# A change to a kernel

A Trainium2 kernel in raw Bass. Each change is traced through the code before it is run; then its result is given, and at the end why.

## The inputs

From the reference program:

~~~python
kernel_name = 'mk_adaln_attn_ffn_d1_seqx_r4_5e171e'
~~~

The reference program's inputs, by name, type and shape:

~~~text
x: float32 [64, 64, 512]
itok_B_1_198: int32 [64]
itok_Bx257_0_4111: int32 [64, 257]
itok_B_37_3939: int32 [64]
L0_cond_weights: float32 [200, 64, 64]
L0_attn_A_log: float32 [512, 16]
L0_attn_D: float32 [512]
L0_attn_x_proj_w: float32 [160, 512]
L0_attn_dt_proj_w: float32 [512, 128]
L0_attn_dt_proj_b: float32 [512]
L0_cond2_Wq: float32 [512, 512]
L0_cond2_Wk: float32 [256, 512]
L0_cond2_Wv: float32 [256, 512]
L0_cond2_Wo: float32 [512, 512]
L0_cond2_q_norm_scale: float32 [64]
L0_cond2_k_norm_scale: float32 [64]
L0_cond2_k_blocks: float32 [4112, 4, 16, 64]
L0_cond2_v_blocks: float32 [4112, 4, 16, 64]
L0_ffn_w_r: float32 [512]
L0_ffn_b_r: float32 []
L0_ffn_w1: float32 [512, 2048]
L0_ffn_b1: float32 [2048]
L0_ffn_w2: float32 [2048, 512]
L0_ffn_b2: float32 [512]
~~~

## The kernel

This version passes the check below. Parts that the changes do not touch are left out, as marked.

~~~python
from contextlib import ExitStack
import numpy as np
import concourse.bass as bass
from concourse import mybir
F32 = mybir.dt.float32
I32 = mybir.dt.int32
ALU = mybir.AluOpType
ACT = mybir.ActivationFunctionType
AX = mybir.AxisListType
P = 128
B, T, D = 64, 64, 512
NTOK = B * T
NCH = D // P
NST = 16
TILE = 512
NT = NTOK // TILE
GRP = 128
NG = NTOK // GRP
H, G, HD = 8, 4, 64
HALF = HD // 2
BLOCK, WINDOW, NBLK = 16, 256, 257
NROW = B // 4 * NBLK * BLOCK
QW = H * HD + H
KV = 2 * G * HD
SCALE = 256.0 ** -0.5
EPS = 1e-6
SUB = 256
RING = 5
NSLOT = 21
# ... lines 30 to 33 left out
NKEY = NSLOT * BLOCK
# ... lines 35 to 40 left out
NWC = NWS // 2
# ... lines 42 to 44 left out
DF = 4 * D
# ... lines 46 to 56 left out
def constants(sheet):
    out, at = [], 0
# ... lines 59 to 65 left out
def early_tiles(early):
    dist, q_0, rope_0 = (early[0][:, a:z] for a, z in ((0, NKEY), (NKEY, NKEY + QW), (NKEY + QW, NKEY + QW + HD)))
    q_scale, q_1, rope_1 = (early[1][:, a:z] for a, z in
                            ((0, 2 * HD), (2 * HD, 2 * HD + QW), (2 * HD + QW, 3 * HD + QW)))
    return (q_scale.rearrange("p (a d) -> p a d", a=2), dist, [q_0, q_1],
            [x.rearrange("p (a f) -> p a f", a=2) for x in (rope_0, rope_1)])
def scan_block(nc, A, S, W, out):
    with ExitStack() as ctx:
        def sb(name, shape, dt=F32):
            return ctx.enter_context(nc.sbuf_tensor(name, shape, dt))
        def sem(name):
            return ctx.enter_context(nc.semaphore(name))
        psum = ctx.enter_context(nc.psum_tensor("scan_psum", [P, 8, 512], F32))
        decay = [psum[:, 2 * i:2 * i + 2, :].rearrange("p b t -> p (b t)") for i in range(2)]
# ... lines 80 to 86 stand in the diff
        neg_a = sb("neg_a", [P, NCH * NST])
        sheet = sb("sheet", [P, NSHEET])
        tau0, tok0, off_in, win_at, own_at, dt_bias, skip_d, a_log, inv, k_scale = constants(sheet)
        w_x = sb("w_x", [P, NCH, 160])
        w_dt = sb("w_dt", [P, D])
        w_qkv = sb("w_qkv", [P, NCH, 1024])
        at = 2 * NCH * TILE
        bc = [kv_at[:, at:at + 2 * NST * SUB].rearrange("p (n k t) -> p n k t", n=NST, k=2),
# ... lines 95 to 98 left out
        x1 = [early[1][:].rearrange("p (c t) -> p c t", c=NCH), sb("x1_1", [P, NCH, SUB])]
        hid = sb("hid", [P, RING, 4, SUB])
        x1_rows = sb("x1_rows", [P, 2, D])
        f_wo, f_w1 = sb("f_wo", [P, NCH, P]), sb("f_w1", [P, NCH, SUB])
# ... lines 103 to 108 left out
        sp_a = [sb(f"sp_a{i}", [P, NCH, GRP]) for i in range(2)]
        qg = [sb(f"qg{i}", [P, QW]) for i in range(2)]
        kvg = [sb(f"kvg{i}", [P, KV]) for i in range(2)]
# ... lines 112 to 117 left out
        k_rs = sb("k_rs", [P, G])
# ... lines 119 to 121 left out
        one_ks = sb("one_ks", [P, 2, HD])
        ints, numbers = sb("ints", [P, NINT], I32), sb("numbers", [P, NINT])
        part, cond_f, len_f, lens_f = (numbers[:, a:z] for a, z in ((0, 1), (1, 1 + NG), (1 + NG, 1 + 2 * NG), (1 + 2 * NG, NINT)))
        lens_i = ints[:, 1 + 2 * NG:NINT]
        pos_f = sb("pos_f", [P, NG])
        w_idx = sb("w_idx", [P, NG], I32)
# ... lines 128 to 142 stand in the diff
        def lay(buf, at, *shape):
            n = int(np.prod(shape))
            view = buf[:, at:at + n]
            if len(shape) == 3:
                view = view.rearrange("p (a b c) -> p a b c", b=shape[1], c=shape[2])
            elif len(shape) == 2:
# ... lines 149 to 185 left out
        st_q = [sem(f"st_q{i}") for i in range(2)]
        st_kv = [sem(f"st_kv{i}") for i in range(2)]
        st_rope = sem("st_rope")
        pe_u, pe_x, pe_z, pe_res = sem("pe_u"), sem("pe_x"), sem("pe_z"), sem("pe_res")
        pe_hc, pe_kv, pe_q = sem("pe_hc"), sem("pe_kv"), sem("pe_q")
        act_u, act_dr, act_sp = sem("act_u"), sem("act_dr"), sem("act_sp")
        act_exp, act_y, act_kv, act_q = sem("act_exp"), sem("act_y"), sem("act_kv"), sem("act_q")
        dve_du, dve_dbu, dve_h = sem("dve_du"), sem("dve_dbu"), sem("dve_h")
# ... lines 194 to 198 left out
        pe_turn, act_x1 = sem("pe_turn"), sem("act_x1")
        ld_wo, ld_fw, pe_fold, act_fold = sem("ld_wo"), sem("ld_fw"), sem("pe_fold"), sem("act_fold")
        st_w, st_r = sem("st_w"), sem("st_r")
        pe_last, act_lc, act_lr = sem("pe_last"), sem("act_lc"), sem("act_lr")
        dve_ls, dve_lk = sem("dve_ls"), sem("dve_lk")
        C_AT = 11
        C_FOUND = C_AT + 3 + 2
        C_BEATS = C_FOUND + NWC
# ... lines 207 to 218 stand in the diff
            return 1 <= n <= NROUTE
        block = ctx.enter_context(nc.Block(no_gpsimd_drain=True))
        class Parts:
            def __init__(self, t, q):
# ... lines 223 to 225 left out
                self.scan = within(0, 4 * NT - 1)
                self.next_scan = within(-1, 4 * NT - 2)
                self.after_scan = within(1, 4 * NT)
# ... lines 229 to 244 left out
        def _(sp):
# ... lines 246 to 292 left out
            def quarter(t, h, q, parts):
# ... lines 294 to 315 left out
                    store_rows(s - 1, 0)
                    store_rows(s - 1, 1)
# ... lines 318 to 324 stand in the diff
                    if s < 4 * NT:
                        wait(sp, pool_k, 5 * (g + 1))
                        sp.dma_start(S["kv_new"][bass.ds(g * GRP, GRP), :], kvg[p][:]).then_inc(st_kv[p], 16)
                if isinstance(t, int) and t == 0 and q == 2:
                    sp.wait_ge(c_a, 5)
                    sp.dma_start(S["cos"], cos[:]).then_inc(st_rope, 16)
                    sp.dma_start(S["sin"], sin[:]).then_inc(st_rope, 16)
                if isinstance(t, int) and t == NT and q < 2:
# ... lines 333 to 346 stand in the diff
                if k == 0:
                    sp.wait_ge(pe_res, NCH * (2 * NT - 1))
                    sp.dma_start(dist, A["dist"]).then_inc(a_const, 16)
                else:
                    sp.wait_ge(pe_q, NG - 2)
                    sp.wait_ge(pe_kv, NG - 2)
                    for i in range(2):
                        sp.dma_start(q_scale[:, i, :], A["q_scale2"][i].partition_broadcast(P)).then_inc(a_const, 16)
                sp.wait_ge(st_q[k], 16)
                sp.dma_start(q_in[k], S["q"][k * GRP:k * GRP + GRP, :]).then_inc(ld_q[k], 16)
                sp.dma_start(rope[k][:, 0, :], S["cos"][:, k * HALF:k * HALF + HALF]).then_inc(ld_q[k], 16)
                sp.dma_start(rope[k][:, 1, :], S["sin"][:, k * HALF:k * HALF + HALF]).then_inc(ld_q[k], 16)
            for dst, src, landed in ((ints, A["ints"], s_ints), (sheet, A["sheet"], s_sheet),
# ... lines 360 to 362 left out
                sp.dma_start(dst[:], src).then_inc(landed, 16)
# ... lines 364 to 495 left out
                    pool.indirect_dma_start(kv_tile(kv_at, b)[:, c, :], None, S["kv_new"],
                                            bass.IndirectOffsetOnAxis(ap=idx_new[:, c, b:b + 1], axis=0),
                                            bounds_check=NTOK - 1, oob_is_err=False).then_inc(ld_kv[b], 16)
# ... lines 499 to 522 left out
        def _(act):
# ... lines 524 to 527 left out
            def weight_blocks(g):
# ... lines 529 to 531 left out
                for b in range(2):
                    rows = slice(64 * b, 64 * b + 64)
                    nc.scalar.copy(w_pair[p][rows, HD * b:HD * b + HD], w_rows[p][rows, :]).then_inc(wpair_ok, 1)
            def take_u(g):
                i, at = place(g)
# ... lines 537 to 547 left out
            def add_bias(g):
                i, at = place(g)
# ... lines 550 to 565 left out
            def first_softplus(hf):
                done, at = (act_sph, act_sp)[hf], slice(2 * hf, 2 * hf + 2)
# ... lines 568 to 583 left out
            def quarter(t, h, q, parts):
                s = 4 * t + q
                def exps(k):
# ... lines 587 to 595 left out
                    wait(act, dve_h, e - 1)
                    at = SUB * (q // 2)
# ... lines 598 to 604 left out
                def sums(t, q, last):
                    c, b = 2 * (q % 2) + last, q // 2
                    act.wait_ge(pe_hc, 8 * (4 * t + q) + 4 * last + 4)
                    if 4 * t + q > 1:
                        act.wait_ge(st_x1[last], 16 * (4 * t + q))
                    nc.scalar.copy(x1_rows[:, :, P * c:P * c + P],
                                   y[c % 2][:, 0:SUB].rearrange("p (g d) -> p g d", g=2)).then_inc(act_y, 1)
                def take_x1(t, q, last):
                    c, b = 2 * (q % 2) + last, q // 2
                    act.wait_ge(pe_turn, 2 * (4 * t + q) + last + 1)
                    if c == 0:
                        wait(act, pe_kv, 4 * t + 2 * b - 2)
                    nc.scalar.copy(x1[b][:, c, :], y[c % 2][:, 0:SUB]).then_inc(act_x1, 1)
                def take_product(n):
                    act.wait_ge(pe_fold, folds(n) + 1)
                    wait(act, st_w, 16 * n)
                    nc.scalar.copy(f_out[:], y[0][:, SUB:2 * SUB]).then_inc(act_fold, 1)
                def take_route(n):
                    act.wait_ge(pe_fold, folds(n))
                    wait(act, st_r, 16 * (n - 1))
                    nc.scalar.copy(r_out[0:1, :], y[1][0:1, SUB:SUB + P]).then_inc(act_fold, 1)
                def take_q():
                    g, p = s - 2, q % 2
                    act.wait_ge(pe_q, g + 1)
                    wait(act, st_q[p], 16 * (g // 2))
                    wait(act, act_ss, 12 * (g - 1))
                    nc.scalar.copy(qg[p][:, 0:D], pro).then_inc(act_q, 1)
                def take_kv():
                    g, p = s - 3, (q + 1) % 2
                    act.wait_ge(pe_kv, g + 1)
                    wait(act, st_kv[p], 16 * (g // 2))
# ... lines 636 to 638 left out
                    nc.scalar.copy(k_raw[:].rearrange("p g d -> p (g d)"), pro[:, 0:G * HD]).then_inc(act_kv, 1)
                def query_squares(g, p, heads):
                    act.wait_ge(act_q, g + 1)
                    wait(act, act_rs, 3 * g)
                    for i in heads:
                        nc.scalar.activation(sq[:, G + i, :], qg[p][:, HD * i:HD * i + HD], ACT.Square,
                                             accum_out=n_ss[:, G + i:G + i + 1]).then_inc(act_ss, 1)
# ... lines 646 to 650 left out
                def key_rms():
                    g = s - 3
                    act.wait_ge(act_ss, 12 * (g + 1) if s < 4 * NT else 12 * g + H)
# ... lines 654 to 659 left out
                    nc.scalar.activation(n_r0[:], n_ln[:], ACT.Exp, scale=-0.5).then_inc(act_rs, 1)
                if isinstance(t, int) and t == NT:
# ... lines 662 to 676 stand in the diff
                        exps(k)
                    if s == 0 and k == 1:
# ... lines 679 to 738 left out
                        cosines(k == 6)
                    if k == (4 if s == 4 * NT - 1 else 7) and parts.third:
# ... lines 741 to 766 stand in the diff
                act.wait_ge(act_lr, 3 * n + 1)
                nc.scalar.activation(last_ln[n][:, 0:w], last_mh[n][:, 0:w], ACT.Ln, scale=-2.0).then_inc(act_lr, 1)
                act.wait_ge(act_lr, 3 * n + 2)
                nc.scalar.activation(last_r0[n][:, 0:w], last_ln[n][:, 0:w], ACT.Exp, scale=-0.5).then_inc(act_lr, 1)
# ... lines 771 to 789 left out
        def _(dve):
            done = [0]
            def link(ins):
                done[0] += 1
                ins.then_inc(c_dve, 1)
                dve.wait_ge(c_dve, done[0])
# ... lines 796 to 879 left out
            def times_b(t, h, q, k):
# ... lines 881 to 887 left out
                wait(dve, pe_hc, e + 1 - RING)
                nc.vector.tensor_tensor(hid[:, e % RING, :, :], du[:, c % 2, :].unsqueeze(1).to_broadcast([P, 4, SUB]),
                                        bc[q // 2][:, 4 * j:4 * j + 4, 0, :], ALU.mult).then_inc(dve_dbu, 1)
            def prepare(t, h, q):
                if t == q == 0:
                    dve.wait_ge(pool_dh, 2)
                elif q % 2 == 0:
                    dve.wait_ge(pool_dl, 4 * t + q + 2)
                elif t == 0 and q == 1:
                    dve.wait_ge(pool_dl, 2)
                wait(dve, dve_dbu, 8 * (4 * t + q))
# ... lines 899 to 938 stand in the diff
                for k in range(8):
                    if k == 7 and parts.next_scan:
                        prepare(*after)
                    if k < 7 and parts.scan:
                        times_b(t, h, q, k + 1)
                    if parts.scan:
# ... lines 945 to 948 left out
                        nc.vector.tensor_tensor_scan(states, decay[k % 2], states, 0.0, ALU.mult, ALU.add
                                                     ).then_inc(dve_h, 1)
# ... lines 951 to 972 left out
        def _(pe):
# ... lines 974 to 992 left out
            def take_last():
                pe.wait_ge(c_idx, C_PLACED)
                pe.wait_ge(act_z, 2)
                for n in range(SC * NWC):
                    j, c = n // NWC, n % NWC
                    mm = nc.tensor.matmul(y[1][0:KC, 0:NKC * B], placed[:, c, j, :],
                                          match[:, c, :].rearrange("p (c j b) -> p j c b", c=NKC, j=SC)[:, j, :, :],
                                          start=(n == 0), stop=(n == SC * NWC - 1))
                mm.then_inc(c_pe, 1)
# ... lines 1002 to 1014 left out
            def project_x(g):
# ... lines 1016 to 1018 left out
                at = GRP * (g % 4)
# ... lines 1020 to 1032 left out
            def quarter(t, h, q, parts):
                s = 4 * t + q
                def project_qkv(j, i):
                    g, b = s - 2, (q // 2 + 1) % 2
                    if j == 0 and i == 0:
                        pe.wait_ge(act_x1, NCH * (2 * t + q // 2))
                        pe.wait_ge(act_z, min(s + 5, NG))
# ... lines 1040 to 1044 left out
                    at = GRP * (q % 2)
                    mm = nc.tensor.matmul(pro, x1[b][:, j, at:at + GRP], w_qkv[:, j, D * i:D * i + D],
                                          start=(j == 0), stop=(j == NCH - 1))
                    if j == NCH - 1:
                        mm.then_inc((pe_q, pe_kv)[i], 1)
                def turn_x1(t, q, last):
                    c, n = 2 * (q % 2) + last, 2 * (4 * t + q) + last
                    pe.wait_ge(act_y, n + 1)
# ... lines 1053 to 1077 stand in the diff
                        pe.wait_ge(ld_fw, 16 * (s // NCH + 1))
                    mm = nc.tensor.matmul(y[0][:, SUB:2 * SUB], f_wo[:, k, :], f_w1[:, k, :], start=False,
                                          stop=(k == NCH - 1), skip_group_check=True)
                    if k == NCH - 1:
                        mm.then_inc(pe_fold, 1)
                def route():
                    pe.wait_ge(ld_wo, 16 * (s + 1))
                    for k in range(NCH):
                        mm = nc.tensor.matmul(y[1][:, SUB:SUB + P], w_r[:, k:k + 1].to_broadcast([P, P]), f_wo[:, k, :],
# ... lines 1087 to 1097 stand in the diff
                        turn_x1(*((t, q - 1) if q else (t - 1, 3)), 1)
                    if k == 5 and parts.scan:
# ... lines 1100 to 1105 stand in the diff
                            if slot == 2 + 13 * n:
                                project_u(g)
                            if slot == 6 + 13 * n:
# ... lines 1109 to 1116 stand in the diff
                                if at[i_kv] <= slot < at[i_kv] + NCH:
                                    project_qkv(slot - at[i_kv], i_kv)
                        if parts.scan:
                            yc = [y[c % 2][:, P * g:P * g + P] for g in range(2)]
                            if i == 0:
                                if k % 4 == 0:
                                    n = NCH * (2 * t + b) + c
                                    wait(pe, act_x1, n - 1)
# ... lines 1125 to 1133 left out
                                    for g in range(2):
                                        at = SUB * b + P * g
# ... lines 1136 to 1157 left out
def attention_ffn_block(nc, A, S, W, out):
    LAST = NG - 1
    NTL = NG // 4
    NH = NF // 2
    with ExitStack() as ctx:
        def sb(name, shape, dt=F32):
            return ctx.enter_context(nc.sbuf_tensor(name, shape, dt))
        def sem(name):
            return ctx.enter_context(nc.semaphore(name))
        psum = ctx.enter_context(nc.psum_tensor("attn_psum", [P, 8, 512], F32))
# ... lines 1168 to 1178 left out
        before = sb("before", [P, P])
        slot_no = sb("slot_no", [P, 1])
        at = 3 * HD + QW
# ... lines 1182 to 1186 left out
        at = NKEY + QW + HD
# ... lines 1188 to 1195 left out
        total = [sb(f"total{i}", [P, 1]) for i in range(4)]
# ... lines 1197 to 1202 left out
        r_idx = [sb(f"r_idx{i}", [P, 1], I32) for i in range(4)]
        r_own, r_gt, r_eq, r_rank = (sb(n, [P, 1]) for n in ("r_own", "r_gt", "r_eq", "r_rank"))
        keep_t = [sb(f"keep_t{i}", [P, P]) for i in range(2)]
        x_rows = [sb(f"x_rows{i}", [P, D]) for i in range(2)]
        w1, w2 = W["w1"], W["w2"]
        at = 3 * HD + QW + 2 * P
        b1, b1_half = W["early"][1][:, at:at + NF], W["early"][1][:, at + NF:at + 2 * NF]
        b2 = sb("b2", [P, D])
# ... lines 1211 to 1221 left out
        ld_xg = [sem(f"ld_xg{i}") for i in range(2)]
        pe_kq, pe_sc, pe_pt, pe_pv = sem("pe_kq"), sem("pe_sc"), sem("pe_pt"), sem("pe_pv")
        pe_a, pe_row, pe_rank, pe_xt = sem("pe_a"), sem("pe_row"), sem("pe_rank"), sem("pe_xt")
        act_kq = sem("act_kq")
        act_far, act_e, act_pt = sem("act_far"), sem("act_e"), sem("act_pt")
        act_o, act_a, act_xt = sem("act_o"), sem("act_a"), sem("act_xt")
# ... lines 1228 to 1234 stand in the diff
        dve_in, dve_hid, dve_y = sem("dve_in"), sem("dve_hid"), sem("dve_y")
        NC, NLATE = 3, 9
        block = ctx.enter_context(nc.Block())
        class Parts:
            def __init__(self, m):
                self.own = m is None or m <= LAST
                self.nxt = m is None or m < LAST
                self.load = m is None or m + 2 <= LAST
                self.prev = m is None or 1 <= m <= LAST + 1
                self.prev2 = m is None or 2 <= m <= LAST + 2
# ... lines 1245 to 1255 left out
        def p_bank(m, u):
            at = 6 if first_pairs(m) and u % 2 else 3
            return psum[0:KC, at, 0:NKC * P]
        def last_tile(t):
            return isinstance(t, int) and t == NTL - 1
        def h_bank(t, s):
            return psum[:, 1 if last_tile(t) and s % 2 else 6, :]
        def y_bank(t, tt):
            return psum[:, 2 if last_tile(t) and tt else 7, :]
# ... lines 1265 to 1300 left out
        def _(pool):
# ... lines 1302 to 1319 left out
            def gather_rows(t, tt):
                wait(pool, dve_keep, 2 * (4 * t + 2 * tt + 2))
                for h in range(2):
                    wait(pool, st_a[h], 16 * (2 * t + tt + 1))
                wait(pool, pe_xt, 2 * t + tt - 1)
                pool.indirect_dma_start(x_rows[tt][:], None, S["a"][0:2 * P * (2 * t + tt + 1), :],
                                        bass.IndirectOffsetOnAxis(ap=r_idx[(2 * t + tt) % 4][:, 0:1], axis=0)
                                        ).then_inc(ld_xg[tt], 16)
            def add_rows(t, tt):
                n = 2 * t + tt
# ... lines 1330 to 1335 stand in the diff
                        gather_rows(i - 1, 0)
                    if i == 1 and s == 7:
# ... lines 1338 to 1341 left out
                    if i > 2 and s in (1, 3):
                        add_rows(i - 3, s // 2)
# ... lines 1344 to 1351 left out
            add_rows(NTL - 3, 0)
            gather_rows(NTL - 2, 1)
            add_rows(NTL - 3, 1)
            gather_rows(NTL - 1, 0)
# ... lines 1356 to 1363 stand in the diff
            def take_q(m, h):
                act.wait_ge(pe_kq, 5 * m + 2)
                wait(act, pe_sc, 8 * (m - 1))
                for gp in range(2):
                    mv = nc.scalar.copy(
# ... lines 1369 to 1371 left out
            def take_k(m, b, gp):
                act.wait_ge(pe_kq, kq_use(m, b, gp) + 1)
                wait(act, pe_sc, 8 * m - 6 + 4 * b + 2 * gp)
                nc.scalar.copy(k_t[b][:, gp, :], k_bank).then_inc(act_kq, 1)
# ... lines 1376 to 1379 left out
            def exps(m, u):
                act.wait_ge(dve_sm, 8 * m + u + 1)
                nc.scalar.activation(prob[u % 4][:], prob[u % 4][:], ACT.Exp, bias=ntop[u % 4][:], scale=-1.0,
                                     accum_out=total[u % 4][:]).then_inc(act_e, 1)
            def take_p(m, u):
                act.wait_ge(pe_pt, 8 * m + u + 1)
                wait(act, pe_pv, 8 * m + u - 1)
                nc.scalar.copy(p_t[u % 2][:].rearrange("p c t -> p (c t)"), p_bank(m, u)).then_inc(act_pt, 1)
# ... lines 1388 to 1463 left out
        def _(dve):
# ... lines 1465 to 1521 left out
            def router_rank(m):
# ... lines 1523 to 1532 left out
                v.tensor_tensor(r_rank[:], r_gt[:], r_eq[:], ALU.add).then_inc(dve_rank, 1)
            def router_keep(m, i, j):
                h = j % 2
                rows = slice(64 * h, 64 * h + 64)
# ... lines 1537 to 1540 left out
                v.tensor_tensor_reduce(r_junk[rows, 3 * P:4 * P], keep_t[h][rows, :], tok_no[rows, :], 1.0, 0.0,
                                       ALU.mult, ALU.add, r_tok[rows, :]).then_inc(dve_tok, 1)
                dve.wait_ge(dve_tok, m + 1)
                n = 2 * i + j // 2
                wait(dve, st_y, 16 * (n - 3))
                v.tensor_scalar(r_idx[n % 4][rows, :], r_tok[rows, :], float(2 * P * n), None, ALU.add
                                ).then_inc(dve_keep, 1)
            def gelu_inner(t, s):
                dve.wait_ge(act_h, NH * t + s + 1)
                v.scalar_tensor_tensor(th[s % 2][:], th[s % 2][:], 1.0 / GELU_C, xh[s % 2][:], ALU.add, ALU.mult
                                       ).then_inc(dve_in, 1)
            def gelu_out(t, s):
                dve.wait_ge(act_th, NH * t + s + 1)
# ... lines 1554 to 1559 stand in the diff
                wait(dve, st_y, 16 * n)
                v.tensor_tensor(y_sb[:], y_bank(t, tt), b2[:], ALU.add).then_inc(dve_y, 1)
            def pair(m, i, j, parts):
                h = j % 2
                for w in range(4):
# ... lines 1565 to 1576 left out
                    if parts.second and j == 0 and w == 0:
                        late = (i - 2, NH - 1)
# ... lines 1579 to 1585 stand in the diff
                            scale_queries(m + 1, 2 * i + j // 2 + h, 1 - h)
                        if w == 1:
# ... lines 1588 to 1612 left out
        def _(pe):
# ... lines 1614 to 1630 left out
            def scores(m, h, u):
                b, gp, gq = unit(u)
                rows = slice(64 * gq, 64 * gq + 64)
# ... lines 1634 to 1758 left out
def program(nc, A, out):
    S = {}
    S["bc"] = nc.dram_tensor("bc_scratch", [NTOK // SUB, 2 * NST, SUB], F32).ap()
    S["q"] = nc.dram_tensor("q_scratch", [NTOK, QW], F32).ap()
    S["kv_new"] = nc.dram_tensor("kv_scratch", [NTOK, KV], F32).ap()
    S["cos"] = nc.dram_tensor("cos_scratch", [P, NG * HALF], F32).ap()
    S["sin"] = nc.dram_tensor("sin_scratch", [P, NG * HALF], F32).ap()
    S["w1"] = nc.dram_tensor("w1_scratch", [P, NCH, DF], F32).ap()
    S["w_or"] = nc.dram_tensor("w_or_scratch", [1, D], F32).ap()
    S["win"] = nc.dram_tensor("win_scratch", [NSLOT, B], F32).ap()
    S["wid"] = nc.dram_tensor("wid_scratch", [NWC, P], F32).ap()
    S["a"] = nc.dram_tensor("a_scratch", [NTOK, D], F32).ap()
    with ExitStack() as ctx:
        W = {"mask_at": ctx.enter_context(nc.sbuf_tensor("mask_at", [P, 1 + B], F32)),
             "idx_old": ctx.enter_context(nc.sbuf_tensor("idx_old", [KC, NKC, B], I32)),
             "idx_new": ctx.enter_context(nc.sbuf_tensor("idx_new", [KC, NKC, B], I32)),
             "ident": ctx.enter_context(nc.sbuf_tensor("ident", [P, P], F32)),
             "kv_at": ctx.enter_context(nc.sbuf_tensor("kv_at", [P, NKV * NKC * KV], F32)),
             "early": [ctx.enter_context(nc.sbuf_tensor(f"early{i}", [P, NCH * SUB], F32)) for i in range(2)]}
# ... lines 1778 to 1783 left out
        W["w1"] = ctx.enter_context(nc.sbuf_tensor("w1", [P, NCH, DF], F32))
        W["w2"] = ctx.enter_context(nc.sbuf_tensor("w2", [P, NF, D], F32))
        attention_ffn_block(nc, A, S, W, out)
def layouts(inp):
# ... lines 1788 to 1817 left out
    table = inp["itok_Bx257_0_4111"]
# ... lines 1819 to 1830 left out
    slot = 2 * np.arange(NWC) + half[:, None]
# ... lines 1832 to 1856 left out
~~~

## The check

Each version is built for the chip and then run in the instruction-level simulator with its race detector on. The run must end, and the outputs must be finite and agree with the reference within bounds. A version can fail by a data race, a semaphore race, a deadlock, NaN or inf, wrong values, a read of memory that it has not written, or a refusal by the build. The simulator fills memory that was never written with NaN and refuses most reads of bytes that still belong to an earlier tile. The race detector takes semaphore waits and drains, with what follows from them, as order. Queue order serves between TensorE's matmuls and transposes, except in the row-tile case below; on another engine it does not order a compute instruction's write after an earlier compute instruction's read, whatever the distance. It also counts as data races, when nothing orders them, two engines on one PSUM bank and 32-partition quadrant, reads included; two matmuls from different row tiles of one tiling mode into one bank and quadrant; and two Pool instructions in which different Q7 cores both read or both write the same 16 partitions, the cores being counted from each operand's start partition. A wait on an engine's compute instruction covers its earlier compute instructions. Most reads of SBUF or PSUM bytes last written under another tensor's name are refused, padding included.

## Change 1, to the kernel above

~~~diff
--- before.py
+++ after.py
@@ -80,7 +80,7 @@
         du = psum[:, 4, 0:2 * SUB].rearrange("p (c t) -> p c t", c=2)
         y = [psum[:, 5 + i, :] for i in range(2)]
         pro = psum[:, 7, :]
-        last_bank = [pro] + [psum[:, i, :] for i in range(4)]
+        last_bank = [psum[:, i, :] for i in range(4)]
         ident, kv_at, early = W["ident"], W["kv_at"], W["early"]
         a_const, ld_old, ld_q, ld_kv = (W[n] for n in ("a_const", "ld_old", "ld_q", "ld_kv"))
         diag_d = sb("diag_d", [P, NCH, P])
@@ -128,15 +128,17 @@
         w_now = [sb(f"w_now{i}", [P, 1], I32) for i in range(2)]
         hid_flat = hid[:].rearrange("p a b c -> p (a b c)")
         ang, turns = (hid_flat[:, 1024 * i:1024 * i + 1024] for i in range(2))
-        last_small = [hid_flat[:, 4096 + 64 * i:4160 + 64 * i] for i in range(5)]
+        last_small = [sp_a[0][:].rearrange("p c t -> p (c t)")[:, 112 * i:112 * i + 112] for i in range(3)]
         last_ss, last_mh, last_ln, last_r0, last_r2, last_r3, last_rs = (
-            [x[:, 8 * n:8 * n + 8] for x in last_small] for n in range(7))
-        last_raw, last_sq, last_kn, last_rot = (
-            [hid_flat[:, 1024 * i + 256 * n:1024 * i + 256 * n + 256] for i in range(1, 4)] for n in range(4))
-        last_sq += [hid_flat[:, 512 * i:512 * i + 512] for i in range(2)]
-        last_cos, last_sin = ([hid_flat[:, 4480 + 128 * i + HD * n:4480 + 128 * i + HD * n + HD] for i in range(3)]
-                              for n in range(2))
-        last_kv = f_w1[:].rearrange("p c n -> p (c n)")[:, 0:KV]
+            [x[:, 16 * n:16 * n + 16] for x in last_small] for n in range(7))
+        last_raw, last_sq, last_turn, last_sum = (
+            [hid_flat[:, 1024 * i + 256 * i * n:1024 * i + 256 * i * n + 256 * i].rearrange("p (a v) -> p a v", a=i)
+             for i in range(1, 3)] for n in range(4))
+        q_sq = hid_flat[:, 0:2 * D]
+        last_tables = sp_a[1][:].rearrange("p c t -> p (c t)")
+        last_cos, last_sin = ([last_tables[:, 128 * i + 64 * i * n:128 * i + 64 * i * n + 64 * i]
+                               .rearrange("p (a d) -> p a d", a=i) for i in range(1, 3)] for n in range(2))
+        last_kv = f_w1[:].rearrange("p c n -> p (c n)").rearrange("p (a v) -> p a v", a=2)
         cos = sb("cos", [P, NG * HALF])
         sin = sb("sin", [P, NG * HALF])
         rem = cos[:]
@@ -207,12 +209,12 @@
         C_MATCH = C_BEATS + NWC
         C_PLACED = C_MATCH + 1 + SC
         N_ZERO = 2 + NCH
-        LAST = [(NG - 3, 1), (NG - 2, 1), (NG - 1, 1), (NG - 2, 0), (NG - 1, 0)]
+        LAST_KEYS = [(NG - 3, 1), (NG - 2, 2)]
         FETCH = [(4 * NT - 3, 2), (4 * NT - 3, 4), (4 * NT - 2, 1), (4 * NT - 2, 3), (4 * NT - 2, 5),
                  (4 * NT - 1, 1), (4 * NT - 1, 3)]
         def last_out(n):
-            g, i = LAST[n]
-            return last_kv if n == 1 else (kvg if i else qg)[g % 2][:]
+            g, k = LAST_KEYS[n]
+            return last_kv if k == 2 else kvg[g % 2][:].unsqueeze(1)
         def folds(n):
             return n + min(n, NROUTE)
         def routed(n):
@@ -318,7 +320,8 @@
                 if parts.fourth:
                     g, p = s - 3, (q + 1) % 2
                     if s == 4 * NT:
-                        store_one(0)
+                        sp.wait_ge(dve_lk, 1)
+                        store_keys(NG - 3, kvg[(NG - 3) % 2][:])
                     wait(sp, act_q, g + 1)
                     wait(sp, pool_qr, g + 1)
                     sp.dma_start(S["q"][bass.ds(g * GRP, GRP), :], qg[p][:]).then_inc(st_q[p], 16)
@@ -333,14 +336,17 @@
                     attention_first(q)
                 if isinstance(t, int) and t == NT and q == 2:
                     store_last()
+            def store_keys(g, rows):
+                sp.dma_start(S["kv_new"][g * GRP:g * GRP + GRP, :], rows).then_inc(st_kv[g % 2], 16)
             def store_last():
-                for n in range(1, len(LAST)):
-                    store_one(n)
-            def store_one(n):
-                g, i = LAST[n]
-                sp.wait_ge(dve_lk, n + 1)
-                dst, done = (S["kv_new"], st_kv) if i else (S["q"], st_q)
-                sp.dma_start(dst[g * GRP:g * GRP + GRP, :], last_out(n)).then_inc(done[g % 2], 16)
+                sp.wait_ge(act_lc, 3)
+                sp.wait_ge(dve_lk, 2)
+                for i in range(2):
+                    store_keys(NG - 2 + i, last_kv[:, i, :])
+                for i in range(2):
+                    g = NG - 2 + i
+                    sp.wait_ge(dve_lk, 3 + i)
+                    sp.dma_start(S["q"][g * GRP:g * GRP + GRP, :], qg[g % 2][:]).then_inc(st_q[g % 2], 16)
             def attention_first(k):
                 q_scale, dist, q_in, rope = early_tiles(early)
                 sp.wait_ge(st_rope, 32)
@@ -662,15 +668,17 @@
                     if q == 0:
                         take_product(s - 1)
                         take_x1(t - 1, 3, 0)
-                        take_last(0)
-                        query_squares(s - 3, (q + 1) % 2, range(2, H))
+                        query_squares(s - 3, (q + 1) % 2, [2, 3])
                         last_rms(0)
+                        query_squares(s - 3, (q + 1) % 2, range(4, H))
                         sums(t - 1, 3, 1)
                         take_x1(t - 1, 3, 1)
                         key_rms()
-                        for n in range(1, len(LAST)):
-                            take_last(n)
-                            last_rms(n)
+                        take_last_keys()
+                        last_rms(1)
+                        take_last_queries(0)
+                        take_last_queries(1)
+                        last_rms(2)
                     return
                 for k in range(8):
                     if parts.scan:
@@ -741,26 +749,26 @@
                         take_q()
                     if k == 7 and parts.third:
                         query_squares(s - 2, q % 2, [0, 1])
-            def take_last(n):
-                g, i = LAST[n]
-                p = g % 2
-                if n:
-                    act.wait_ge(pe_last, n)
-                else:
-                    act.wait_ge(pe_kv, g + 1)
-                    act.wait_ge(pe_hc, 8 * 4 * NT - 1)
-                if n == 1:
-                    act.wait_ge(pe_fold, folds(4 * NT))
-                elif i:
-                    act.wait_ge(st_kv[p], 16 * (g // 2))
-                if i:
-                    nc.scalar.copy(last_out(n)[:, G * HD:KV], last_bank[n][:, G * HD:KV])
-                    nc.scalar.copy(last_raw[n], last_bank[n][:, 0:G * HD]).then_inc(act_lc, 1)
-                else:
-                    act.wait_ge(st_q[p], 16 * (g // 2))
-                    nc.scalar.copy(qg[p][:, 0:D], last_bank[n]).then_inc(act_lc, 1)
+                    if k == 7 and s == 4 * NT - 1:
+                        take_third_last()
+            def take_third_last():
+                act.wait_ge(pe_kv, NG - 2)
+                act.wait_ge(pe_hc, 8 * 4 * NT - 4)
+                act.wait_ge(st_kv[(NG - 3) % 2], 16 * ((NG - 3) // 2))
+                nc.scalar.copy(kvg[(NG - 3) % 2][:, G * HD:KV], pro[:, G * HD:KV])
+                nc.scalar.copy(last_raw[0][:, 0, :], pro[:, 0:G * HD]).then_inc(act_lc, 1)
+            def take_last_keys():
+                act.wait_ge(pe_last, 1)
+                act.wait_ge(pe_fold, folds(4 * NT))
+                nc.scalar.copy(last_raw[1], psum[:, 0:2, 0:G * HD]).then_inc(act_lc, 1)
+                nc.scalar.copy(last_kv[:, :, G * HD:KV], psum[:, 0:2, G * HD:KV]).then_inc(act_lc, 1)
+            def take_last_queries(i):
+                p = (NG - 2 + i) % 2
+                act.wait_ge(pe_last, 2 + i)
+                act.wait_ge(st_q[p], 16 * (NG // 2 - 1))
+                nc.scalar.copy(qg[p][:, 0:D], last_bank[2 + i]).then_inc(act_lc, 1)
             def last_rms(n):
-                w = G if LAST[n][1] else H
+                w = (G, 2 * G, 2 * H)[n]
                 act.wait_ge(dve_ls, n + 1)
                 nc.scalar.activation(last_mh[n][:, 0:w], last_ss[n][:, 0:w], ACT.Identity, scale=-0.5 / HD,
                                      bias=eps_half[:]).then_inc(act_lr, 1)
@@ -899,40 +907,65 @@
                 at, c = SUB * (q // 2), 2 * (q % 2)
                 nc.vector.tensor_tensor(du, delta[h][:, c:c + 2, at:at + SUB], u[h][:, c:c + 2, at:at + SUB], ALU.mult
                                         ).then_inc(dve_du, 1)
+            def last_tables_of(n):
+                g, k = LAST_KEYS[n]
+                for out, table, j in ((last_cos[n], cos, 0), (last_sin[n], sin, 1)):
+                    done = v.tensor_tensor(
+                        out.rearrange("p k (a f) -> p k a f", a=2),
+                        table[:, g * HALF:(g + k) * HALF].rearrange("p (k f) -> p k f", k=k).unsqueeze(2)
+                        .to_broadcast([P, k, 2, HALF]),
+                        one_ks[:, j, :].rearrange("p (a f) -> p a f", a=2).unsqueeze(1)
+                        .to_broadcast([P, k, 2, HALF]), ALU.mult)
+                return done
+            def newton(n, w):
+                r0, r2, r3 = (x[n][:, 0:w] for x in (last_r0, last_r2, last_r3))
+                dve.wait_ge(act_lr, 3 * n + 3)
+                link(v.tensor_tensor(r2, r0, r0, ALU.mult))
+                link(v.tensor_tensor(r3, r2, last_mh[n][:, 0:w], ALU.mult))
+                return r0, r3
+            def last_keys(n):
+                g, k = LAST_KEYS[n]
+                w = k * G
+                raw, sq_, turned, total = last_raw[n], last_sq[n], last_turn[n], last_sum[n]
+                heads = [x.rearrange("p k (g d) -> p k g d", g=G) for x in (raw, turned, total)]
+                dve.wait_ge(act_lc, n + 1)
+                link(v.tensor_tensor(sq_, raw, raw, ALU.mult))
+                v.reduce_sum(last_ss[n][:, 0:w], sq_.rearrange("p k (g d) -> p (k g) d", g=G), AX.X).then_inc(dve_ls, 1)
+                if n == 0:
+                    link(last_tables_of(0))
+                for i in range(k):
+                    for j in range(2):
+                        v.tensor_tensor(heads[1][:, i, :, HALF * j:HALF * j + HALF],
+                                        heads[0][:, i, :, HALF * (1 - j):HALF * (1 - j) + HALF],
+                                        last_sin[n][:, i, HALF * j:HALF * j + HALF].unsqueeze(1)
+                                        .to_broadcast([P, G, HALF]), ALU.mult)
+                for i in range(k):
+                    straight = v.tensor_tensor(heads[2][:, i], heads[0][:, i], last_cos[n][:, i, :].unsqueeze(1)
+                                               .to_broadcast([P, G, HD]), ALU.mult)
+                link(straight)
+                link(v.tensor_tensor(total, total, turned, ALU.add))
+                r0, r3 = newton(n, w)
+                rs = last_rs[n][:, 0:w]
+                link(v.scalar_tensor_tensor(rs, r3, 1.5, r0, ALU.add, ALU.mult))
+                v.tensor_tensor(last_out(n)[:, :, 0:G * HD].rearrange("p k (g d) -> p k g d", g=G), heads[2],
+                                rs.rearrange("p (k g) -> p k g", k=k).unsqueeze(3).to_broadcast([P, k, G, HD]),
+                                ALU.mult).then_inc(dve_lk, 1)
+            def last_queries():
+                for i in range(2):
+                    raw = qg[(NG - 2 + i) % 2][:, 0:D]
+                    dve.wait_ge(act_lc, 4 + i)
+                    squares = v.tensor_tensor(q_sq[:, D * i:D * i + D], raw, raw, ALU.mult)
+                link(squares)
+                v.reduce_sum(last_ss[2], q_sq.rearrange("p (h d) -> p h d", h=2 * H), AX.X).then_inc(dve_ls, 1)
+                r0, r3 = newton(2, 2 * H)
+                for i in range(2):
+                    v.scalar_tensor_tensor(qg[(NG - 2 + i) % 2][:, D:QW], r3[:, H * i:H * i + H], 1.5,
+                                           r0[:, H * i:H * i + H], ALU.add, ALU.mult).then_inc(dve_lk, 1)
             def last_groups():
-                for n, (g, i) in enumerate(LAST):
-                    p, w = g % 2, G if i else H
-                    raw = last_raw[n] if i else qg[p][:, 0:D]
-                    dve.wait_ge(act_lc, n + 1)
-                    link(v.tensor_tensor(last_sq[n], raw, raw, ALU.mult))
-                    v.reduce_sum(last_ss[n][:, 0:w], last_sq[n].rearrange("p (h d) -> p h d", h=w), AX.X
-                                 ).then_inc(dve_ls, 1)
-                    if i:
-                        for out, table, j in ((last_cos[n], cos, 0), (last_sin[n], sin, 1)):
-                            k_table = v.tensor_tensor(
-                                out.rearrange("p (a f) -> p a f", a=2),
-                                table[:, g * HALF:g * HALF + HALF].unsqueeze(1).to_broadcast([P, 2, HALF]),
-                                one_ks[:, j, :].rearrange("p (a f) -> p a f", a=2), ALU.mult)
-                        link(k_table)
-                    r0, r2, r3, rs = (x[n][:, 0:w] for x in (last_r0, last_r2, last_r3, last_rs))
-                    dve.wait_ge(act_lr, 3 * n + 3)
-                    link(v.tensor_tensor(r2, r0, r0, ALU.mult))
-                    link(v.tensor_tensor(r3, r2, last_mh[n][:, 0:w], ALU.mult))
-                    if not i:
-                        v.scalar_tensor_tensor(qg[p][:, D:QW], r3, 1.5, r0, ALU.add, ALU.mult).then_inc(dve_lk, 1)
-                        continue
-                    link(v.scalar_tensor_tensor(rs, r3, 1.5, r0, ALU.add, ALU.mult))
-                    k_in, k_on, k_by, k_to = (x.rearrange("p (g d) -> p g d", g=G) for x in
-                                              (raw, last_kn[n], last_rot[n], last_out(n)[:, 0:G * HD]))
-                    link(v.tensor_tensor(k_on, k_in, rs.unsqueeze(2).to_broadcast([P, G, HD]), ALU.mult))
-                    for j in range(2):
-                        k_half = v.tensor_tensor(k_by[:, :, HALF * j:HALF * j + HALF],
-                                                 k_on[:, :, HALF * (1 - j):HALF * (1 - j) + HALF],
-                                                 last_sin[n][:, HALF * j:HALF * j + HALF].unsqueeze(1)
-                                                 .to_broadcast([P, G, HALF]), ALU.mult)
-                    link(k_half)
-                    link(v.tensor_tensor(k_in, k_on, last_cos[n].unsqueeze(1).to_broadcast([P, G, HD]), ALU.mult))
-                    v.tensor_tensor(k_to, k_in, k_by, ALU.add).then_inc(dve_lk, 1)
+                last_keys(0)
+                link(last_tables_of(1))
+                last_keys(1)
+                last_queries()
             def quarter(t, h, q, parts):
                 s = 4 * t + q
                 after = (t, h, q + 1) if q < 3 else (t + 1, 1 - h, 0)
@@ -1053,25 +1086,23 @@
                     for g in range(2):
                         mm = nc.tensor.transpose(y[c % 2][:, P * g:P * g + P], x1_rows[:, g, P * c:P * c + P], ident[:])
                     mm.then_inc(pe_turn, 1)
-                def last_start(j):
-                    g, i = LAST[1]
-                    at = GRP * (g % 2)
-                    if j == 0:
-                        pe.wait_ge(act_x1, NCH * 2 * NT - 1)
+                def last_keys(i, j):
+                    if j < 2 and i == j == 0:
+                        pe.wait_ge(act_x1, NCH * (2 * NT - 1) + 2)
                         pe.wait_ge(dve_h, 32 * NT - 1)
-                    nc.tensor.matmul(last_bank[1], x1[1][:, j, at:at + GRP], w_qkv[:, j, D * i:D * i + D],
-                                     start=(j == 0), stop=False)
-                def last_groups():
-                    pe.wait_ge(act_x1, NCH * 2 * NT)
-                    for n in range(1, len(LAST)):
-                        g, i = LAST[n]
-                        at = GRP * (g % 2)
-                        if n == 3:
-                            pe.wait_ge(dve_h, 32 * NT)
-                        for j in range(NCH - 1 if n == 1 else 0, NCH):
-                            mm = nc.tensor.matmul(last_bank[n], x1[1][:, j, at:at + GRP], w_qkv[:, j, D * i:D * i + D],
-                                                  start=(j == 0), stop=(j == NCH - 1))
+                    if j > 1 and i == 0:
+                        pe.wait_ge(act_x1, NCH * (2 * NT - 1) + j + 1)
+                    mm = nc.tensor.matmul(last_bank[i], x1[1][:, j, GRP * i:GRP * i + GRP], w_qkv[:, j, D:2 * D],
+                                          start=(j == 0), stop=(j == NCH - 1))
+                    if i and j == NCH - 1:
                         mm.then_inc(pe_last, 1)
+                def last_queries(i):
+                    if i == 0:
+                        pe.wait_ge(dve_h, 32 * NT)
+                    for j in range(NCH):
+                        mm = nc.tensor.matmul(last_bank[2 + i], x1[1][:, j, GRP * i:GRP * i + GRP], w_qkv[:, j, 0:D],
+                                              start=(j == 0), stop=(j == NCH - 1))
+                    mm.then_inc(pe_last, 1)
                 def product(k):
                     if k == 0:
                         pe.wait_ge(ld_wo, 16 * (s + 1))
@@ -1087,11 +1118,12 @@
                                               start=False, stop=(k == NCH - 1), skip_group_check=True)
                     mm.then_inc(pe_fold, 1)
                 if isinstance(t, int) and t == NT and q == 0:
-                    last_start(0)
+                    last_keys(1, 2)
                     turn_x1(t - 1, 3, 1)
-                    last_start(1)
-                    last_start(2)
-                    last_groups()
+                    for i in range(2):
+                        last_keys(i, 3)
+                    for i in range(2):
+                        last_queries(i)
                 for k in range(8):
                     c, b, e = 2 * (q % 2) + k // 4, q // 2, 8 * s + k
                     if k == 1 and parts.scan and parts.after_scan:
@@ -1100,6 +1132,12 @@
                         turn_x1(t, q, 0)
                     if k == 2 and routed(s):
                         route()
+                    if s == 4 * NT - 1 and k == 6:
+                        for j in range(2):
+                            for i in range(2):
+                                last_keys(i, j)
+                    if s == 4 * NT - 1 and k == 7:
+                        last_keys(0, 2)
                     for i in range(4):
                         slot = 4 * k + i
                         for n, g in enumerate(parts.first):
@@ -1109,8 +1147,9 @@
                                 project_x(g)
                             if slot == 11 + 13 * n:
                                 project_dt(g)
-                        if parts.scan and 20 <= slot < 24:
-                            product(slot - 20)
+                        fold_at = 8 if s == 4 * NT - 1 else 20
+                        if parts.scan and fold_at <= slot < fold_at + NCH:
+                            product(slot - fold_at)
                         if parts.third:
                             at = (4, 14) if s == 4 * NT - 1 else (16, 23)
                             for i_kv in range(2):
@@ -1228,7 +1267,7 @@
         dve_qc, dve_qt, dve_q, dve_mask = sem("dve_qc"), sem("dve_qt"), sem("dve_q"), sem("dve_mask")
         dve_sm, dve_sh, dve_p = sem("dve_sm"), sem("dve_sh"), sem("dve_p")
         dve_rc, dve_s, dve_rank, dve_keep = sem("dve_rc"), sem("dve_s"), sem("dve_rank"), sem("dve_keep")
-        dve_tok = sem("dve_tok")
+        dve_tok, dve_xs = sem("dve_tok"), sem("dve_xs")
         st_y = sem("st_y")
         pe_h, pe_y = sem("pe_h"), sem("pe2_y")
         act_h, act_th = sem("act_h"), sem("act_th")
@@ -1330,6 +1369,17 @@
                 pool.wait_ge(dve_y, n + 1)
                 pool.indirect_dma_start(out, bass.IndirectOffsetOnAxis(ap=r_idx[n % 4][:, 0:1], axis=0), y_sb[:], None,
                                         compute_op=ALU.add).then_inc(st_y, 16)
+            def gather_sums(tt):
+                n = 2 * NTL - 2 + tt
+                pool.wait_ge(pe_xt, n + 1)
+                pool.indirect_dma_start(x_rows[tt][:], None, out,
+                                        bass.IndirectOffsetOnAxis(ap=r_idx[n % 4][:, 0:1], axis=0)
+                                        ).then_inc(ld_xg[tt], 16)
+            def put_rows(tt):
+                n = 2 * NTL - 2 + tt
+                pool.wait_ge(dve_y, n + 1)
+                pool.indirect_dma_start(out, bass.IndirectOffsetOnAxis(ap=r_idx[n % 4][:, 0:1], axis=0), x_rows[tt][:], None
+                                        ).then_inc(st_y, 16)
             def eight(i):
                 for s in range(NKV):
                     if s == (3 if i == 1 else 5):
@@ -1356,8 +1406,10 @@
             add_rows(NTL - 2, 0)
             gather_rows(NTL - 1, 1)
             add_rows(NTL - 2, 1)
-            add_rows(NTL - 1, 0)
-            add_rows(NTL - 1, 1)
+            for tt in range(2):
+                gather_sums(tt)
+            for tt in range(2):
+                put_rows(tt)
             pool.wait_ge(st_y, 16 * 2 * NTL)
         @block.scalar
         def _(act):
@@ -1554,6 +1606,13 @@
                 wait(dve, pe_y, 2 * t)
                 v.scalar_tensor_tensor(ffn_hid[:, 2 * s:2 * s + 2, :], th[s % 2][:], 1.0, xh[s % 2][:], ALU.add, ALU.mult
                                        ).then_inc(dve_hid, 1)
+            def add_sums(tt):
+                dve.wait_ge(ld_xg[tt], 16 * (NTL + 1))
+                v.tensor_tensor(x_rows[tt][:], x_rows[tt][:], b2[:], ALU.add).then_inc(dve_xs, 1)
+            def take_last_y(tt):
+                dve.wait_ge(dve_xs, tt + 1)
+                dve.wait_ge(pe_y, 2 * NTL - 1 + tt)
+                v.tensor_tensor(x_rows[tt][:], y_bank(NTL - 1, tt), x_rows[tt][:], ALU.add).then_inc(dve_y, 1)
             def take_y(t, tt):
                 n = 2 * t + tt
                 dve.wait_ge(pe_y, n + 1)
@@ -1579,7 +1638,12 @@
                     if late:
                         gelu_inner(*late)
                     if parts.second and j in (1, 2):
-                        if w == 0:
+                        if w == 0 and j == 1 and last_tile(i - 2):
+                            add_sums(0)
+                            add_sums(1)
+                        if w == 0 and last_tile(i - 2):
+                            take_last_y(j - 1)
+                        elif w == 0:
                             take_y(i - 2, j - 1)
                     if parts.nxt:
                         if w == 0:
~~~

### Trace

1. Hunks in order.
- `last_bank` drops bank 7 and becomes banks 0 to 3.
- The `last_*` scratch moves: small values to `sp_a[0]`, tables to `sp_a[1]`, raw/sq/turn/sum to `hid` slots 1 to 3, `q_sq` to slot 0, `last_kv` to all of `f_w1`.
- `LAST` becomes `LAST_KEYS`. SP stores change (`store_keys`, `store_last`).
- ACT at s = 4·NT is reordered, and `take_third_last` is added at k = 7 of s = 4·NT−1.
- DVE's final groups are rewritten.
- PE starts the last keys at k = 6 and k = 7 of the last quarter, and its `product` moves from slots 20..23 to slots 8..11 there.
- In the FFN block, the last tile gathers `out`, adds on DVE and scatters. `dve_tok` gains a neighbour, `dve_xs`.

2. Scratch shapes. NT = 8 and NG = 32, so 4·NT = 32, and the last scan number is e = 255. `last_small` takes 3·112 = 336 of 512 columns, and seven 16-wide fields fill 112. Tables end at 384 + 128 = 512. `last_raw` is 1024..1280 and 2048..2560; `last_sum` ends at 4096. `last_kv` is 2·512 = 1024 columns, the whole of `f_w1`. All fit.

3. Are the `hid` slots free? Slot e % 5 gives 251→1, 252→2, 253→3, 254→4, 255→0. `take_third_last` writes slot 1 after `act.wait_ge(pe_hc, 8 * 4 * NT - 4)`, which is 252, so e = 251 has been consumed. `take_last_keys` writes slot 2 after `pe_last` 1, which comes after every scan matmul on PE. `q_sq` follows `act_lc` 5, hence `pe_last` 3. Clean. Earlier users of `sp_a` are in omitted lines; DVE follows ACT through `act_lc`, and nothing further is printed.

4. Do banks 0 and 1 collide with `decay[0]`? It is last read by scan 254 (k = 6). `last_keys(0,0)` waits `dve_h` ≥ 255, which is that scan. ACT's k = 7 exponentials use banks 2 and 3, and `last_queries(0)` waits `dve_h` 256 before writing bank 2. No collision.

5. Does PE block at k = 7? `last_keys(0, 2)` waits `act_x1` ≥ 4·15 + 3 = 63, which is `take_x1(t - 1, 3, 0)` at ACT's s = 32. Before it ACT needs `pe_kv` 30 (slot 17 of s = 31), `pe_hc` 252 (k = 3), `pe_fold` (now slot 11) and `pe_turn` 63 (k = 5). All are issued by PE before k = 7, so this does not hang. The move of `product` to slot 8 exists for exactly this: at slot 20 it would also have come before k = 7.

6. Accumulation of the moved product. It writes `y[0][:, SUB:2 * SUB]` with `start=False`, so its columns must have clear bits. In s = 31, c = 2 for k = 0..3, so bank 5 is the open scan bank, presumably restarted at k = 0; the start flags are in lines left out. The Trainium skill's PSUM page states that one start clears the whole bank's bits, so disjoint columns overwrite and then add. The transposes at k = 5 may clear bits again but leave the data. No wrong value is shown.

7. Who reads that product, and is bank 5 quiet then? ACT at s = 32 first runs `take_product(31)`: `act.wait_ge(pe_fold, folds(n) + 1)`, then `nc.scalar.copy(f_out[:], y[0][:, SUB:2 * SUB])`. Before the change, the fold increment came at slot 23, after `turn_x1(t, q, 0)` at the top of k = 5. That call transposes into `y[c % 2]` with c = 2, which is `y[0]`, bank 5. So `pe_fold` used to cover those transposes. Now it comes at slot 11 (k = 2), before them.

8. Does another wait order the k = 5 transposes before ACT's read? Candidates in ACT's printed program:
- `take_third_last` waits `pe_kv` 30, set at slot 14 + 3 = 17 (k = 4), before k = 5.
- It waits `pe_hc` 252, the matmul of e = 251 at k = 3. The removed `take_last(0)` waited for 255, but it stood after `take_product` anyway.
- `exps(7)` waits `dve_h` 254, scan 253. DVE issued `times_b` for 254 before that, waiting `pe_hc` 254 + 1 − 5 = 250. That reaches only k = 1.
- `wait(act, st_w, 16 * n)` concerns the store of the earlier product.
- `pe_turn` 63, which does cover the transposes, is waited for in `take_x1(t - 1, 3, 0)`, the line after `take_product`.

9. Does the reverse order hold, transposes after the read? `turn_x1` waits `act_y` n + 1 = 63, made by `sums(7, 3, 0)` on ACT in s = 31. That is before `take_product`, so it does not hold PE until the copy is done. Hence the ACT read of bank 5 and the PE transposes into bank 5, over the same quadrants, are unordered on printed lines. Different columns do not help: the PSUM page says an access of two engines to one bank × quadrant collides, whatever the addresses. Some ACT lines of s = 31 (679 to 738) are omitted, but `act_x1`'s count shows `take_x1(3,0)` is not among them.

10. Semaphores of the stores. `store_last` waits `act_lc` 3 and `dve_lk` 2, then 3 and 4; increments come in that order from one engine each. `st_q` 16·15 = 240 matches fifteen earlier stores per parity; `st_kv[1]` 224 matches fourteen. Clean.

11. FFN tail. `gather_sums` waits `pe_xt` n + 1, so `x_rows[tt]` has been read by PE. `ld_xg` reaches 16·(NTL + 1). `take_last_y` waits `dve_xs` and `pe_y`, then increments `dve_y`, which `put_rows` awaits. The gather from `out` is issued after `add_rows(NTL - 2, 1)` without a wait on its `st_y`; the indices offset by 2·P·n name other rows, so the actual bytes differ. What orders the base write of `out` is in omitted lines.

12. Weighing. The fault found is in step 9: moving `product` earlier takes away the order that `pe_fold` gave between bank 5's k = 5 transposes and ACT's copy. A detector going by order would report it whatever the timing. The unordered `out` gather is a weaker second, of the same kind. Numbers and liveness appear sound, so the forecast is a data race on PSUM, with some doubt left by the omitted ACT lines.

Verdict before the run: it fails with a data race (chance of passing: 36 in 100).

### Result

The version failed with a data race.

~~~text
PsumBankConflict: PSUM bank conflict (core 0): Activation READ(scan_psum) and the earlier PE WRITE(scan_psum) both use PSUM bank 5, partitions 0-31, and nothing orders them: the earlier instruction is PE instruction #3359 and engine Activation is only synchronized with PE instructions through #3351.
Prior Instruction I-11804 :  PE Matmult out=[dt.float32@scan_psum_set+2688:[[4096, 128], [1, 128]]] in=[dt.float32@ident_set:[[128, 128], [1, 128]], dt.float32@x1_rows_set+768:[[1024, 128], [1, 128]]] start_tensor_calc=True stop_tensor_calc=True is_transpose=True tile_size=(128, 128) tile_position=(0, 0)  update:S[pe_turn]++1
Current Instruction I-6046 : ACT TensorCopy wait:S[st_w]>=496 out=[dt.float32@f_out_set:[[256, 128], [1, 256]]] in=[dt.float32@scan_psum_set+2816:[[4096, 128], [1, 256]]]  update:S[act_fold]++1
~~~

## Trying a fix

Step 9 of the trace already found this fault. In the message the ACT copy I-6046 is `take_product(31)` with `st_w` ≥ 496; the earlier PE write #3359 is a `turn_x1` transpose updating `pe_turn`, on bank 5. ACT is synchronized only through #3351. The copy must wait for `pe_turn` 63.

~~~diff
--- before.py
+++ after.py
@@ -667,4 +667,5 @@
                 if isinstance(t, int) and t == NT:
                     if q == 0:
+                        act.wait_ge(pe_turn, 2 * s - 1)
                         take_product(s - 1)
                         take_x1(t - 1, 3, 0)
~~~

At s = 32 the new count is 63, which the k = 5 transposes supply, so ACT's copy follows them. PE then leaves bank 5 alone on the printed lines. Those transposes need only `act_y` 63 from s = 31, and `take_x1` waits for the same 63 directly afterwards, so no cycle arises. The remaining risk is a second, hidden fault: reused `sp_a` or `hid` scratch, or the unordered gather from `out`. Chance of passing: 77 in 100.

The patched version passed the check.

The run confirms that a wait for `pe_turn` 63 before `take_product(31)` orders the pair, and it showed no second fault; the patched version was not run on a chip. The patch cures the fault with a real order. It gives up starting that copy before the k = 5 transposes end, while the moved fold stays. Placing `take_product(s - 1)` after `take_x1(t - 1, 3, 0)`, which already waits for 63, would also do, though no run tested it.

## Why change 1 failed

The deciding rule is in the Trainium skill's PSUM page and in the check: two engines on one bank and quadrant must be ordered, whatever the columns. Of PE's own instructions, a wait on a PE increment covers only those that PE issued up to it. Before the change the fold's increment at slot 23 stood after the transposes and so protected the copy.

On a chip an overlap raises `PSUM_COLLISION` and mostly spoils the read; whether this pair's timing overlaps there is not run.

The trace in hindsight. The trace's forecast was right. Steps 7 to 9 decided it, and they hold.

In step 3, "`q_sq` follows `act_lc` 5, hence `pe_last` 3" is false. `last_queries` waits `4 + i`, so the first half is written after `act_lc` 4, hence `pe_last` 2. That still follows every scan matmul on PE, so slot 0 stays safe.

Step 5 says that the move of `product` to slot 8 "exists for exactly this". Its own next words refute that: slots 20 to 23 are k = 5, which also comes before k = 7, so the wait at k = 7 does not need the move.

Steps 3, 6, 8, 9 and 11 rested partly on left-out lines. The failing run confirms that no omitted ACT line supplies the order in steps 8 and 9.

Step 12 counts the gather from `out` without a wait on `st_y` as a weaker second fault. It is none by this check: the gather stands in the patched version too, which passed, and step 11 itself says that the rows differ.

To carry over. When an instruction that increments a semaphore is moved earlier on its engine, list the instructions it no longer follows. Check that whatever stands behind a wait on that semaphore, read or write, still has an order against each of them where one of the two writes bytes that the other uses, or where two engines touch one PSUM bank and quadrant, at other columns too.
